# A change to a kernel

A Trainium2 kernel in raw Bass. Each change is traced through the code before it is run; then its result is given, and at the end why.

## The inputs

The reference program's inputs, by name, type and shape:

~~~text
x: float32 [8, 128, 16, 16]
L0_conv_Wq: float32 [128, 128]
L0_conv_bq: float32 [128]
L0_conv_Wk: float32 [128, 128]
L0_conv_bk: float32 [128]
L0_conv_Wv: float32 [128, 128]
L0_conv_bv: float32 [128]
L1_conv_w_in: float32 [256, 128]
L1_conv_b_in: float32 [256]
L1_conv_dw_w: float32 [224, 1, 7, 7]
L1_conv_dw_b: float32 [224]
L1_conv_pw0_w: float32 [64, 32]
L1_conv_pw0_b: float32 [64]
L1_conv_pw1_w: float32 [128, 64]
L1_conv_pw1_b: float32 [128]
L1_conv_w_out: float32 [128, 128]
L1_conv_b_out: float32 [128]
~~~

## The kernel

This version passes the check below.

~~~python
from contextlib import ExitStack
import concourse.bass as bass
from concourse import mybir
F32 = mybir.dt.float32
F32R = mybir.dt.float32r
ALU = mybir.AluOpType
ACT = mybir.ActivationFunctionType
AX_X = mybir.AxisListType.X
C = 128
B, H, W = 8, 16, 16
HW = H * W
NTOK = B * HW
S = 4
GN = 4
K = 7
PAD = K // 2
GC = C // H
PITCH = W + PAD
ROW = 160
BW = B * W
CH = 512
NCH = NTOK // CH
IPC = CH // HW
QUAD = 4
EPS = 1e-5
POOL_CHUNKS = (0, 1, 3)
POOL_RESIDUAL_AT = 3
POOL_RESIDUAL = (1, 2, 3)
ACT_IMAGES = (3, 5, 7)
WARM = (6, 2, 5, 5, 2, 2, 3, 5)
DVE_BLOCKS = [(0, c) for c in range(5, GC)] + [(3, c) for c in range(GC)]
POOL_BLOCKS = [(q, c) for q in (1, 2) for c in range(GC)]
ACT_BLOCKS = [(0, c) for c in range(5)] + [(q, c) for q in (4, 5) for c in range(GC)]
ACT_HEAD = 5
COUT = 16
H0_HI_AT, PW0_AFTER, P0_AT, H1_HI_AT = 8, 12, 14, 18
ROWS = IPC * H + (IPC - 1) * PAD
STACK = PAD + (ROWS + 2 * PAD) * PITCH
OFF_BLOCK = -1e30
DIMS = (C // 4, C // 2, C)
DVE_CH = 32
DVE_AT = DIMS[2] - DVE_CH
MOVED_BY_DVE = (0, 1)
ACCS = 2
PARTS = ((0, 0, 4, 0, 32), (1, 0, 4, 0, 64), (1, 32, 4, 1, 0), (2, 0, DVE_AT // GC, 1, 32))
GROUPS = [(part, j) for part in PARTS for j in range(part[2])]
G0 = [[part[0] for part, _ in GROUPS].index(s) for s in range(3)]
NGR = [[part[0] for part, _ in GROUPS].count(s) for s in range(3)]
NG = sum(NGR)
NQ = NG // QUAD
EARLY = [("wq", C), ("wk", C), ("wv", C), ("ident", C), ("offmask", C), ("blk", GC),
         ("bq", 1), ("bk", 1), ("bv", 1), ("b_inA", 1), ("b_inB", 1), ("pw0_b", 1), ("pw1_b", 1),
         ("b_out", 1), ("eps", 1), ("dw_b", NG)]
LATE = [("dve_taps", K * K), ("dve_bias", 1), ("w_in", 2 * C), ("pw0", DIMS[1]), ("pw1", C), ("w_out", C)]
def columns(layout):
    at, out = 0, {}
    for name, n in layout:
        out[name] = (at, at + n)
        at += n
    return out, at
E_COL, E_N = columns(EARLY)
L_COL, L_N = columns(LATE)
def build(nc, x, gavg, early, late, taps, out):
    with ExitStack() as ctx:
        def sb(name, shape, dt=F32):
            return ctx.enter_context(nc.sbuf_tensor(name, shape, dt))
        def sem(name):
            return ctx.enter_context(nc.semaphore(name))
        x_sb = sb("x_sb", [C, B, H, W])
        x1 = sb("x1", [C, B, H, W])
        x1n = sb("x1n", [C, B, HW])
        g_sb = sb("g_sb", [C, C])
        e_sb = sb("e_sb", [C, E_N])
        l_sb = sb("l_sb", [C, L_N])
        taps_sb = sb("taps_sb", [C, NG, K, H])
        toep = sb("toep", [C, NG, K, GC, H])
        abcA = sb("abcA", [C, H, ROW])
        abcB = sb("abcB", [C, H, ROW])
        cin = sb("cin", [C, NG, ROW])
        cout = x1n[:, :, :].rearrange("p b n -> p (b n)").rearrange("p (g n) -> p g n", n=BW)
        dw = [sb("dw0", [C, H, BW]),
              x_sb[:, :, :, :].rearrange("p b h w -> p (b h w)").rearrange("p (h n) -> p h n", h=H),
              sb("dw2", [C, H, BW])]
        abcU = sb("abcU", [C, NCH, STACK])
        stack = sb("stack", [C, STACK])
        acc = sb("acc", [C, ACCS, ROWS, W])
        summed = sb("summed", [C, IPC, HW])
        p0 = abcA[:, :, :].rearrange("p h r -> p (h r)")[0:DIMS[1], 0:NTOK].rearrange("p (k h n) -> p k h n", k=NCH, h=H)
        dwU = abcU[:, :, :].rearrange("p k n -> p (k n)")[:, 0:NTOK].rearrange(
            "p (b h w) -> p b h w", b=B, h=H)
        parts = sb("parts", [C, H, BW], F32R)
        pw0_hi, pw0_lo = (sb(n, [2 * DIMS[0], DIMS[1]], F32R) for n in ("pw0_hi", "pw0_lo"))
        pw1_hi, pw1_lo = (sb(n, [2 * DIMS[1], C], F32R) for n in ("pw1_hi", "pw1_lo"))
        room = [[t[:, :, :].rearrange("p h n -> p (h n)"), 0] for t in (dw[0], dw[2])]
        def tmp(*shape):
            n = 1
            for d in shape:
                n *= d
            r = next(r for r in room if r[1] + n <= NTOK)
            at, r[1] = r[1], r[1] + n
            names = "abc"[:len(shape)]
            dims = {m: d for m, d in zip(names, shape)}
            return r[0][:, at:at + n].rearrange(f"p ({' '.join(names)}) -> p {' '.join(names)}", **dims)
        st = sb("st", [C, B, 6])
        colsum = tmp(B, H, S)
        sums = tmp(2, B, H)
        pairs = tmp(len(POOL_CHUNKS) * IPC, HW // 2)
        dev = sb("dev", [C, B, 2])
        dev2 = sb("dev2", [C, B, 2])
        vpart = sb("vpart", [C, B, 2])
        std = sb("std", [C, B])
        warm = sb("warm", [C, 3])
        a1 = sb("a1", [C, B])
        centred = tmp(2, B, H)
        normed = tmp(2, B, H)
        q_sb = tmp(C)
        k_sb = tmp(C)
        v_sb = tmp(C)
        score = tmp(C)
        nmax = sb("nmax", [C, 1])
        probs = tmp(C)
        rsum = sb("rsum", [C, 1])
        rinv = sb("rinv", [C, 1])
        pnorm = tmp(C)
        pT = tmp(C)
        o_sb = tmp(B, H)
        mdiff = sb("mdiff", [C, B])
        msum = sb("msum", [C, B])
        m2 = sb("m2", [C, B])
        rcen = tmp(B, H)
        rsq = sb("rsq", [C, B])
        within = sb("within", [C, B])
        vbias = sb("vbias", [C, 1])
        xrow = tmp(B, H)
        yrow = tmp(B, H)
        ysum = sb("ysum", [C, B])
        yd = tmp(B, H)
        yd2 = tmp(B, H)
        yq = sb("yq", [C, B])
        v2 = sb("v2", [C, B])
        std2 = sb("std2", [C, B])
        mean2 = sb("mean2", [C, B])
        a2 = sb("a2", [C, B])
        b2 = sb("b2", [C, B])
        bank = [ctx.enter_context(nc.psum_tensor(f"bank{i}", [C, CH], F32)) for i in range(8)]
        conv_bank = [bank[4], bank[5], bank[6]]
        psM, psV = bank[6], bank[7]
        psQ, psK, psVt, psS = bank[0], bank[1], bank[2], bank[3]
        psP, psO = bank[4], bank[0]
        unread = bank[5]
        def ecol(name, rows=C):
            a, b = E_COL[name]
            return e_sb[0:rows, a:b]
        def lcol(name, rows=C):
            a, b = L_COL[name]
            return l_sb[0:rows, a:b]
        x_in = [sem(f"x_in{i}") for i in range(NCH)]
        gavg_in, early_in, late_in = sem("gavg_in"), sem("early_in"), sem("late_in")
        taps_in = [sem(f"taps_in{i}") for i in range(3)]
        pairs_done, colsum_pool = sem("pairs_done"), sem("colsum_pool")
        stats_done, mean_ps, vpart_done, var_ps = sem("stats_done"), sem("mean_ps"), sem("vpart_done"), sem("var_ps")
        std_done, std2_done = sem("std_done"), sem("std2_done")
        normed_done, qk_ps, v_ps, q_done, k_done, v_done = (
            sem("normed_done"), sem("qk_ps"), sem("v_ps"), sem("q_done"), sem("k_done"), sem("v_done"))
        score_ps, score_done, exp_done, pnorm_done = sem("score_ps"), sem("score_done"), sem("exp_done"), sem("pnorm_done")
        pT_ps, pT_done, o_ps = sem("pT_ps"), sem("pT_done"), sem("o_ps")
        ysum_done, mean2_ps, v2_done, var2_ps = sem("ysum_done"), sem("mean2_ps"), sem("v2_done"), sem("var2_ps")
        affine_done, vbias_done = sem("affine_done"), sem("vbias_done")
        x1n_dve, x1n_act = sem("x1n_dve"), sem("x1n_act")
        inA_ps, inB_ps, inA_done, inB_done = sem("inA_ps"), sem("inB_ps"), sem("inA_done"), sem("inB_done")
        toep_dve, toep_pool, toep_act = sem("toep_dve"), sem("toep_pool"), sem("toep_act")
        inU_done, stack_in, tap_step, stack_done, stack_back = (
            sem("inU_done"), sem("stack_in"), sem("tap_step"), sem("stack_done"), sem("stack_back"))
        moved_dve, moved_act = sem("moved_dve"), sem("moved_act")
        p0_done, h1_hi_done, h1_lo_done = sem("p0_done"), sem("h1_hi_done"), sem("h1_lo_done")
        pw0_hi_done, pw1_hi_done, pw_lo_done = sem("pw0_hi_done"), sem("pw1_hi_done"), sem("pw_lo_done")
        h0_hi_done, h0_lo_done = sem("h0_hi_done"), sem("h0_lo_done")
        o_done, x1_pool, x1_biased = sem("o_done"), sem("x1_pool"), sem("x1_biased")
        cin_in = [sem(f"cin_in{g}") for g in range(NG)]
        conv_ps, conv_done = sem("conv_ps"), sem("conv_done")
        dw_in = [sem(f"dw_in{i}") for i in range(3)]
        h0_done, pw0_ps, h1_done, pw1_ps, h2_done, out_ps = (
            sem("h0_done"), sem("pw0_ps"), sem("h1_done"), sem("pw1_ps"), sem("h2_done"), sem("out_ps"))
        y_done = [sem("y_act"), sem("y_dve")]
        stored = sem("stored")
        dve_step = sem("dve_step")
        pads_done = sem("pads_done")
        x1n_need = []
        for k in range(NCH):
            upto = range((k + 1) * IPC)
            x1n_need.append((len([b for b in upto if b not in ACT_IMAGES]), len([b for b in upto if b in ACT_IMAGES])))
        def inner(t):
            return t[:, :, PAD:PAD + B * PITCH].rearrange("p h (b s) -> p b h s", s=PITCH)[:, :, :, 0:W]
        def pair(t, k):
            return t[:, :, k * IPC * W:(k + 1) * IPC * W]
        def channels(tile, first, g):
            (_, _, n, _, _), j = GROUPS[g]
            return tile[first + j:first + j + n * (GC - 1) + 1:n, :, :]
        def send_back(queue, g):
            stage, first = GROUPS[g][0][0:2]
            queue.dma_start(channels(dw[stage], first, g), cout[:, g % COUT, :]).then_inc(dw_in[stage], 16)
        def pw0_out(k):
            return bank[k][0:DIMS[1], :]
        def image(t, b):
            return t[:, :, b * W:(b + 1) * W]
        def last_out(b):
            i, at = ((4 + b // IPC, b % IPC * HW) if b < B // 2 else ((6, 7, 0, 1)[b - B // 2], 0))
            return bank[i][:, at:at + HW].rearrange("p (h w) -> p h w", h=H)
        def move_back(copy, k, done):
            copy(pair(dw[2][DVE_AT:C], k).rearrange("p h (b w) -> p b h w", w=W),
                 dwU[DVE_AT:C, k * IPC:(k + 1) * IPC]).then_inc(done, 1)
        def take_first_bits(k, s):
            return nc.scalar.copy(pair(parts, k)[0:DIMS[s]], pair(dw[s][0:DIMS[s]], k))
        def take_last_bits(k, s):
            return nc.gpsimd.tensor_tensor(pair(parts, k)[DIMS[s]:2 * DIMS[s]], pair(dw[s][0:DIMS[s]], k),
                                           pair(parts, k)[0:DIMS[s]].bitcast(F32), ALU.subtract)
        def cout_free(eng, g):
            if g >= COUT:
                s = GROUPS[g - COUT][0][0]
                eng.wait_ge(dw_in[s], 16 * NGR[s])
        def wait_matrices(eng, q):
            for blocks, done in ((DVE_BLOCKS, toep_dve), (POOL_BLOCKS, toep_pool), (ACT_BLOCKS, toep_act)):
                if any(b[0] == q for b in blocks):
                    eng.wait_ge(done, 1 + max(i for i, b in enumerate(blocks) if b[0] == q))
        def matrices_at(q, c):
            at = slice(q * QUAD, (q + 1) * QUAD)
            return toep[:, at, :, c, :], taps_sb[:, at], ecol("blk")[:, c:c + 1]
        block = ctx.enter_context(nc.Block())
        @block.sync
        def _(sp):
            for k in range(NCH):
                sp.dma_start(x_sb[:, k * IPC:(k + 1) * IPC, :, :].rearrange("c b h w -> c b (h w)"),
                             x[k * IPC:(k + 1) * IPC].rearrange("b c h w -> c b (h w)")).then_inc(x_in[k], 16)
            sp.dma_start(e_sb[:, :], early).then_inc(early_in, 16)
            for s in range(3):
                sp.dma_start(taps_sb[:, G0[s]:G0[s] + NGR[s]], taps[:, G0[s]:G0[s] + NGR[s]]).then_inc(taps_in[s], 16)
            sp.dma_start(l_sb[:, :], late).then_inc(late_in, 16)
            sp.wait_ge(pads_done, 1)
            for g in range(NG):
                tile, first = GROUPS[g][0][3:5]
                sp.wait_ge((inA_done, inB_done)[tile], NCH)
                sp.dma_start(cin[:, g, :], channels((abcA, abcB)[tile], first, g)).then_inc(cin_in[g], 16)
                if g == 0:
                    sp.wait_ge(inU_done, NCH)
                    sp.dma_start(stack[:, :], abcU[DVE_AT:C, :, :]).then_inc(stack_in, 16)
            for g in range(G0[1], NG):
                if g == NG - 2:
                    sp.wait_ge(stack_done, 1)
                    sp.dma_start(dwU[DVE_AT:C].rearrange("p b h w -> p (b h w)"),
                                 summed[:, :, :].rearrange("p b n -> p (b n)")).then_inc(stack_back, 16)
                sp.wait_ge(conv_done, g + 1)
                send_back(sp, g)
            for first, end, done, n in [(0, 2, 0, 1), (2, 4, 0, 2), (4, 6, 1, 2), (6, 8, 1, 4)]:
                sp.wait_ge(y_done[done], n)
                sp.dma_start(out[first:end].rearrange("b c h w -> c b (h w)"),
                             x1[:, first:end].rearrange("c b h w -> c b (h w)")).then_inc(stored, 16)
            sp.wait_ge(stored, 16 * 4)
        @block.gpsimd
        def _(pool):
            for n, k in enumerate(POOL_CHUNKS):
                im, half = slice(k * IPC, (k + 1) * IPC), slice(n * IPC, (n + 1) * IPC)
                pool.wait_ge(x_in[k], 16)
                xs = x_sb[:, im].rearrange("p b h w -> p (b h w)").rearrange("p (n s) -> p n s", s=2)
                nc.gpsimd.tensor_tensor(pairs[:, half], xs[:, :, 0], xs[:, :, 1], ALU.add).then_inc(pairs_done, 1)
                pool.wait_ge(pairs_done, n + 1)
                ps = pairs[:, half].rearrange("p b n -> p (b n)").rearrange("p (n s) -> p n s", s=2)
                nc.gpsimd.tensor_tensor(colsum[:, im].rearrange("p b h v -> p (b h v)"), ps[:, :, 0], ps[:, :, 1],
                                        ALU.add).then_inc(colsum_pool, 1)
            nc.gpsimd.memset(abcA[:, :, :], 0.0)
            nc.gpsimd.memset(abcB[:, :, :], 0.0)
            nc.gpsimd.memset(abcU[:, :, :], 0.0).then_inc(pads_done, 1)
            pool.wait_ge(early_in, 16)
            for n, (q, c) in enumerate(POOL_BLOCKS):
                if n == POOL_RESIDUAL_AT:
                    pool.wait_ge(o_done, 1)
                    for k in POOL_RESIDUAL:
                        im = slice(k * IPC, (k + 1) * IPC)
                        nc.gpsimd.tensor_tensor(
                            x1[:, im].rearrange("p b h w -> p (b h) w"), x_sb[:, im].rearrange("p b h w -> p (b h) w"),
                            o_sb[:, im].rearrange("p b h -> p (b h)").unsqueeze(2).to_broadcast([C, IPC * H, W]),
                            ALU.add).then_inc(x1_pool, 1)
                pool.wait_ge(taps_in[1], 16)
                block_at, taps_at, mask = matrices_at(q, c)
                nc.gpsimd.tensor_scalar(block_at, taps_at, mask, 1.0, ALU.mult, ALU.mult).then_inc(toep_pool, 1)
            pool.wait_ge(x1n_dve, B - len(ACT_IMAGES))
            pool.wait_ge(x1n_act, len(ACT_IMAGES))
            pool.wait_ge(x1_pool, len(POOL_RESIDUAL))
            for k in range(NCH):
                im = slice(k * IPC, (k + 1) * IPC)
                nc.gpsimd.tensor_scalar(x1[:, im], x1[:, im], ecol("b_out"), 1.0, ALU.add, ALU.mult
                                        ).then_inc(x1_biased, 1)
            for whole, hi, lo, hi_done in ((lcol("pw0", 2 * DIMS[0]), pw0_hi, pw0_lo, pw0_hi_done),
                                           (lcol("pw1"), pw1_hi, pw1_lo, pw1_hi_done)):
                pool.wait_ge(hi_done, 1)
                nc.gpsimd.tensor_tensor(lo[:, :], whole, hi[:, :].bitcast(F32), ALU.subtract).then_inc(pw_lo_done, 1)
            for g in range(G0[1]):
                pool.wait_ge(conv_done, g + 1)
                send_back(pool, g)
            pool.wait_ge(dw_in[0], 16 * NGR[0])
            pool.wait_ge(inA_done, NCH)
            for k in range(NCH):
                at = pair(dw[0][0:DIMS[0]], k).rearrange("p h (b w) -> p b h w", w=W)
                nc.gpsimd.tensor_tensor(at, inner(abcA)[0:DIMS[0], k * IPC:(k + 1) * IPC], at, ALU.mult
                                        ).then_inc(h0_done, 1)
            for k in range(NCH):
                pool.wait_ge(h0_hi_done, k + 1)
                take_last_bits(k, 0).then_inc(h0_lo_done, 1)
            pool.wait_ge(dw_in[1], 16 * NGR[1])
            for k in range(NCH):
                pool.wait_ge(p0_done, k + 1)
                at = pair(dw[1][0:DIMS[1]], k)
                nc.gpsimd.tensor_tensor(at, p0[:, k], at, ALU.mult).then_inc(h1_done, 1)
            for k in range(NCH):
                pool.wait_ge(h1_hi_done, k + 1)
                take_last_bits(k, 1).then_inc(h1_lo_done, 1)
        @block.scalar
        def _(act):
            act.dma_start(g_sb[:, :], gavg).then_inc(gavg_in, 16)
            act.wait_ge(gavg_in, 16)
            nc.scalar.activation(warm[:, 0:1], g_sb[:, 0:1], ACT.Sqrt)
            act.wait_ge(early_in, 16)
            act.wait_ge(var_ps, 1)
            nc.scalar.activation(std[:, :], psV[:, 0:B], ACT.Sqrt, bias=ecol("eps")).then_inc(std_done, 1)
            nc.scalar.activation(warm[:, 1:2], g_sb[:, 0:1], ACT.Exp)
            act.wait_ge(qk_ps, 1)
            nc.scalar.activation(q_sb[:, :], psQ[:, 0:C], ACT.Identity, bias=ecol("bq")).then_inc(q_done, 1)
            act.wait_ge(score_done, 1)
            nc.scalar.activation(probs[:, :], score[:, :], ACT.Exp, bias=nmax[:, :], accum_out=rsum[:, :]
                                 ).then_inc(exp_done, 1)
            act.wait_ge(v_ps, 1)
            nc.scalar.copy(v_sb[:, :], psVt[:, 0:C]).then_inc(v_done, 1)
            nc.scalar.activation(warm[:, 2:3], g_sb[:, 0:1], ACT.Sqrt)
            act.wait_ge(taps_in[2], 16)
            todo = list(ACT_BLOCKS)
            def next_matrices():
                block_at, taps_at, mask = matrices_at(*todo.pop(0))
                nc.scalar.activation(block_at, taps_at, ACT.Copy, scale=mask).then_inc(toep_act, 1)
            for _ in range(ACT_HEAD):
                next_matrices()
            act.wait_ge(var2_ps, 1)
            nc.scalar.activation(std2[:, :], psV[:, 0:B], ACT.Sqrt, bias=ecol("eps"), scale=8.0 / (GN * HW)
                                 ).then_inc(std2_done, 1)
            act.wait_ge(affine_done, 1)
            for b in ACT_IMAGES:
                if b // IPC in POOL_RESIDUAL:
                    act.wait_ge(x1_pool, POOL_RESIDUAL.index(b // IPC) + 1)
                nc.scalar.activation(x1n[:, b, :], x1[:, b, :, :].rearrange("p h w -> p (h w)"), ACT.Identity,
                                     bias=b2[:, b:b + 1], scale=a2[:, b:b + 1]).then_inc(x1n_act, 1)
            act.wait_ge(pads_done, 1)
            for k in range(NCH):
                act.wait_ge(inA_ps, k + 1)
                nc.scalar.activation(inner(abcA)[0:DVE_AT, k * IPC:(k + 1) * IPC],
                                     bank[k][0:DVE_AT, :].rearrange("p (b h w) -> p b h w", b=IPC, h=H),
                                     ACT.Identity, bias=ecol("b_inA", DVE_AT)).then_inc(inA_done, 1)
            for k in range(NCH):
                act.wait_ge(inB_ps, k + 1)
                nc.scalar.activation(inner(abcB)[:, k * IPC:(k + 1) * IPC],
                                     bank[4 + k][:, :].rearrange("p (b h w) -> p b h w", b=IPC, h=H),
                                     ACT.Identity, bias=ecol("b_inB")).then_inc(inB_done, 1)
            nc.scalar.copy(pw0_hi[:, :], lcol("pw0", 2 * DIMS[0])).then_inc(pw0_hi_done, 1)
            nc.scalar.copy(pw1_hi[:, :], lcol("pw1")).then_inc(pw1_hi_done, 1)
            act.wait_ge(inB_ps, NCH)
            for g in range(NG):
                cout_free(act, g)
                act.wait_ge(conv_ps, g + 1)
                nc.scalar.activation(cout[:, g % COUT, :], conv_bank[g % 3][:, 0:BW], ACT.Identity,
                                     bias=ecol("dw_b")[:, g:g + 1]).then_inc(conv_done, 1)
                if todo:
                    next_matrices()
                if g - H0_HI_AT in range(NCH):
                    k = g - H0_HI_AT
                    act.wait_ge(h0_done, k + 1)
                    take_first_bits(k, 0).then_inc(h0_hi_done, 1)
                if g - P0_AT in range(NCH):
                    k = g - P0_AT
                    act.wait_ge(pw0_ps, k + 1)
                    nc.scalar.activation(p0[:, k], pw0_out(k).rearrange("p (h n) -> p h n", h=H),
                                         ACT.Identity, bias=ecol("pw0_b", DIMS[1])).then_inc(p0_done, 1)
                if g - H1_HI_AT in range(NCH):
                    k = g - H1_HI_AT
                    act.wait_ge(h1_done, k + 1)
                    take_first_bits(k, 1).then_inc(h1_hi_done, 1)
            act.wait_ge(stack_back, 16)
            for k in range(NCH):
                if k not in MOVED_BY_DVE:
                    move_back(nc.scalar.copy, k, moved_act)
            for k in range(NCH // 2):
                act.wait_ge(out_ps, (k + 1) * IPC)
                nc.scalar.copy(x1[:, k * IPC:(k + 1) * IPC].rearrange("p b h w -> p (b h w)"), bank[4 + k][:, :]
                               ).then_inc(y_done[0], 1)
        @block.vector
        def _(dve):
            steps = [0]
            def link(ins):
                steps[0] += 1
                ins.then_inc(dve_step, 1)
                dve.wait_ge(dve_step, steps[0])
            for k in range(NCH):
                dve.wait_ge(x_in[k], 16)
                for b in range(k * IPC, (k + 1) * IPC):
                    nc.vector.bn_stats(st[:, b, :], x_sb[:, b, :, :].rearrange("p h w -> p (h w)")
                                       ).then_inc(stats_done, 1)
            def column_sums(k):
                im = slice(k * IPC, (k + 1) * IPC)
                return nc.vector.tensor_reduce(
                    colsum[:, im], x_sb[:, im].rearrange("p b h (v s) -> p b h v s", s=S), AX_X, ALU.add)
            column_sums(2)
            dve.wait_ge(stats_done, B)
            dve.wait_ge(mean_ps, 1)
            link(nc.vector.tensor_tensor(dev[:, :, :], st[:, :, 1:6:3],
                                         psM[:, 0:B].unsqueeze(2).to_broadcast([C, B, 2]), ALU.subtract))
            link(nc.vector.tensor_tensor(dev2[:, :, :], dev[:, :, :], dev[:, :, :], ALU.mult))
            nc.vector.scalar_tensor_tensor(vpart[:, :, :], st[:, :, 2:6:3], 2.0 / HW, dev2[:, :, :],
                                           ALU.mult, ALU.add).then_inc(vpart_done, 1)
            dve.wait_ge(colsum_pool, len(POOL_CHUNKS))
            link(nc.vector.tensor_reduce(
                sums[:, 0, :, :], colsum[:, :, :, :].rearrange("p b (u s) v -> p (b u) v s", s=S), AX_X, ALU.add))
            def centre(half):
                return nc.vector.scalar_tensor_tensor(
                    centred[:, half, :, :], sums[:, half, :, :], 1.0 / H,
                    psM[:, 0:B].unsqueeze(2).to_broadcast([C, B, H]), ALU.mult, ALU.subtract)
            def normalise(half):
                nc.vector.tensor_tensor(normed[:, half, :, :], centred[:, half, :, :],
                                        a1[:, :].unsqueeze(2).to_broadcast([C, B, H]), ALU.mult
                                        ).then_inc(normed_done, 1)
            link(centre(0))
            dve.wait_ge(std_done, 1)
            link(nc.vector.reciprocal(a1[:, :], std[:, :]))
            normalise(0)
            link(nc.vector.tensor_reduce(sums[:, 1, :, :], colsum[:, :, :, :], AX_X, ALU.add))
            dve.wait_ge(early_in, 16)
            dve.wait_ge(qk_ps, 2)
            nc.vector.tensor_scalar(k_sb[:, :], psK[:, 0:C], ecol("bk"), None, ALU.add).then_inc(k_done, 1)
            link(centre(1))
            dve.wait_ge(score_ps, 1)
            link(nc.vector.scalar_tensor_tensor(score[:, :], psS[:, 0:C], float(C) ** -0.5, ecol("offmask"),
                                                ALU.mult, ALU.add))
            nc.vector.tensor_reduce(nmax[:, :], score[:, :], AX_X, ALU.max, negate=True).then_inc(score_done, 1)
            normalise(1)
            nc.vector.tensor_tensor(mdiff[:, :], st[:, :, 1], st[:, :, 4], ALU.subtract)
            nc.vector.tensor_tensor(msum[:, :], st[:, :, 1], st[:, :, 4], ALU.add)
            nc.vector.tensor_tensor(m2[:, :], st[:, :, 2], st[:, :, 5], ALU.add)
            nc.vector.tensor_scalar(vbias[:, :], ecol("bv"), float(W), None, ALU.mult).then_inc(vbias_done, 1)
            dve.wait_ge(exp_done, 1)
            link(nc.vector.reciprocal(rinv[:, :], rsum[:, :]))
            nc.vector.tensor_scalar(pnorm[:, :], probs[:, :], rinv[:, :], None, ALU.mult).then_inc(pnorm_done, 1)
            link(nc.vector.tensor_tensor(mdiff[:, :], mdiff[:, :], mdiff[:, :], ALU.mult))
            nc.vector.scalar_tensor_tensor(m2[:, :], mdiff[:, :], HW / 4.0, m2[:, :], ALU.mult, ALU.add)
            link(nc.vector.scalar_tensor_tensor(rcen[:, :, :], msum[:, :].unsqueeze(2).to_broadcast([C, B, H]),
                                                -W / 2.0, sums[:, 1, :, :], ALU.mult, ALU.add))
            link(nc.vector.tensor_tensor(rcen[:, :, :], rcen[:, :, :], rcen[:, :, :], ALU.mult))
            dve.wait_ge(pT_ps, 1)
            nc.vector.tensor_copy(pT[:, :], psP[:, 0:C]).then_inc(pT_done, 1)
            nc.vector.tensor_reduce(rsq[:, :], rcen[:, :, :], AX_X, ALU.add)
            dve.wait_ge(vbias_done, 1)
            link(nc.vector.tensor_scalar(xrow[:, :, :], sums[:, 1, :, :], 1.0 / W, vbias[:, :], ALU.mult, ALU.add))
            link(nc.vector.scalar_tensor_tensor(within[:, :], rsq[:, :], -1.0 / W, m2[:, :], ALU.mult, ALU.add))
            nc.vector.tensor_scalar(within[:, :], within[:, :], 0.0, None, ALU.max)
            dve.wait_ge(o_ps, 1)
            link(nc.vector.scalar_tensor_tensor(yrow[:, :, :].rearrange("p b h -> p (b h)"), psO[:, 0:C], float(W),
                                                xrow[:, :, :].rearrange("p b h -> p (b h)"), ALU.mult, ALU.add))
            nc.vector.tensor_reduce(ysum[:, :], yrow[:, :, :], AX_X, ALU.add).then_inc(ysum_done, 1)
            nc.vector.tensor_scalar(o_sb[:, :, :].rearrange("p b h -> p (b h)"), psO[:, 0:C], ecol("bv"),
                                    float(W), ALU.add, ALU.mult).then_inc(o_done, 1)
            dve.wait_ge(o_done, 1)
            def residual(k):
                im = slice(k * IPC, (k + 1) * IPC)
                return nc.vector.tensor_tensor(
                    x1[:, im].rearrange("p b h w -> p (b h) w"), x_sb[:, im].rearrange("p b h w -> p (b h) w"),
                    o_sb[:, im].rearrange("p b h -> p (b h)").unsqueeze(2).to_broadcast([C, IPC * H, W]), ALU.add)
            dve.wait_ge(mean2_ps, 1)
            link(nc.vector.scalar_tensor_tensor(yd[:, :, :], psM[:, 0:B].unsqueeze(2).to_broadcast([C, B, H]),
                                                -8.0 / (GN * H), yrow[:, :, :], ALU.mult, ALU.add))
            link(nc.vector.tensor_tensor(yd2[:, :, :], yd[:, :, :], yd[:, :, :], ALU.mult))
            link(nc.vector.tensor_reduce(yq[:, :], yd2[:, :, :], AX_X, ALU.add))
            nc.vector.scalar_tensor_tensor(v2[:, :], yq[:, :], float(W), within[:, :], ALU.mult, ALU.add
                                           ).then_inc(v2_done, 1)
            nc.vector.tensor_scalar(mean2[:, :], psM[:, 0:B], 8.0 / (GN * H), None, ALU.mult)
            link(residual(0))
            dve.wait_ge(std2_done, 1)
            link(nc.vector.reciprocal(a2[:, :], std2[:, :]))
            nc.vector.scalar_tensor_tensor(b2[:, :], psM[:, 0:B], -8.0 / (GN * H), a2[:, :],
                                           ALU.mult, ALU.mult).then_inc(affine_done, 1)
            for b in range(B):
                if b // IPC in POOL_RESIDUAL:
                    dve.wait_ge(x1_pool, POOL_RESIDUAL.index(b // IPC) + 1)
                if b not in ACT_IMAGES:
                    nc.vector.tensor_scalar(x1n[:, b, :], x1[:, b, :, :].rearrange("p h w -> p (h w)"),
                                            mean2[:, b:b + 1], a2[:, b:b + 1], ALU.subtract, ALU.mult
                                            ).then_inc(x1n_dve, 1)
            dve.wait_ge(pads_done, 1)
            for k in range(NCH):
                dve.wait_ge(inA_ps, k + 1)
                at = abcU[DVE_AT:C, k, PAD + PAD * PITCH:PAD + PAD * PITCH + W]
                at = bass.AP(at.tensor, at.offset, [at.ap[0], [(H + PAD) * PITCH, IPC], [PITCH, H], [1, W]])
                nc.vector.tensor_scalar(at, bank[k][DVE_AT:C, :].rearrange("p (b h w) -> p b h w", b=IPC, h=H),
                                        ecol("b_inA")[DVE_AT:C], None, ALU.add).then_inc(inU_done, 1)
            for q, c in DVE_BLOCKS:
                dve.wait_ge(taps_in[0 if q == 0 else 2], 16)
                block_at, taps_at, mask = matrices_at(q, c)
                nc.vector.tensor_scalar(block_at, taps_at, mask, None, ALU.mult).then_inc(toep_dve, 1)
            dve.wait_ge(late_in, 16)
            dve.wait_ge(stack_in, 16)
            for n in range(K * K):
                at = stack[:, n // K * PITCH + n % K:n // K * PITCH + n % K + 1]
                src = bass.AP(at.tensor, at.offset, [at.ap[0], [PITCH, ROWS], [1, W]])
                dst = acc[:, n % ACCS, :, :]
                tap = lcol("dve_taps")[:, n:n + 1]
                if n == 0:
                    ins = nc.vector.tensor_scalar(dst, src, tap, lcol("dve_bias"), ALU.mult, ALU.add)
                elif n < ACCS:
                    ins = nc.vector.tensor_scalar(dst, src, tap, None, ALU.mult)
                else:
                    if (n - ACCS) % (ACCS - 1) == 0:
                        dve.wait_ge(tap_step, n - 1)
                    ins = nc.vector.scalar_tensor_tensor(dst, src, tap, dst, ALU.mult, ALU.add)
                ins.then_inc(tap_step, 1)
            dve.wait_ge(tap_step, K * K)
            halves = []
            for n in range(ACCS):
                at = acc[:, n, 0, :]
                halves.append(bass.AP(at.tensor, at.offset, [at.ap[0], [(H + PAD) * W, IPC], [1, HW]]))
            nc.vector.tensor_tensor(summed[:, :, :], halves[0], halves[1], ALU.add).then_inc(stack_done, 1)
            dve.wait_ge(stack_back, 16)
            for k in MOVED_BY_DVE:
                move_back(nc.vector.tensor_copy, k, moved_dve)
            dve.wait_ge(dw_in[2], 16 * NGR[2])
            dve.wait_ge(moved_dve, len(MOVED_BY_DVE))
            for b in range(B):
                if b // IPC not in MOVED_BY_DVE:
                    dve.wait_ge(moved_act, NCH - len(MOVED_BY_DVE))
                dve.wait_ge(pw1_ps, b // IPC + 1)
                nc.vector.scalar_tensor_tensor(
                    image(dw[2], b), image(bank[b // IPC][:, :].rearrange("p (h n) -> p h n", h=H), b % IPC),
                    ecol("pw1_b"), image(dw[2], b), ALU.add, ALU.mult).then_inc(h2_done, 1)
            dve.wait_ge(x1_biased, NCH)
            for b in range(B // 2, B):
                dve.wait_ge(out_ps, b + 1)
                nc.vector.tensor_tensor(x1[:, b], x1[:, b], last_out(b), ALU.add).then_inc(y_done[1], 1)
        @block.tensor
        def _(pe):
            mm = nc.tensor.matmul
            gavg = g_sb[:, :]
            def keep_warm(n):
                for _ in range(n):
                    mm(unread[:, 0:C], gavg, gavg, start=True, stop=True)
            pe.wait_ge(gavg_in, 16)
            keep_warm(WARM[0])
            pe.wait_ge(stats_done, B)
            mm(psM[:, 0:B], gavg, st[:, :, 1], start=True, stop=False)
            mm(psM[:, 0:B], gavg, st[:, :, 4], start=False, stop=True).then_inc(mean_ps, 1)
            keep_warm(WARM[1])
            pe.wait_ge(vpart_done, 1)
            mm(psV[:, 0:B], gavg, vpart[:, :, 0], start=True, stop=False)
            mm(psV[:, 0:B], gavg, vpart[:, :, 1], start=False, stop=True).then_inc(var_ps, 1)
            keep_warm(WARM[2])
            pe.wait_ge(early_in, 16)
            pe.wait_ge(normed_done, 1)
            mm(psQ[:, 0:C], ecol("wq"), normed[:, 0, :, :], start=True, stop=True).then_inc(qk_ps, 1)
            mm(psK[:, 0:C], ecol("wk"), normed[:, 0, :, :], start=True, stop=True).then_inc(qk_ps, 1)
            pe.wait_ge(q_done, 1)
            pe.wait_ge(k_done, 1)
            mm(psS[:, 0:C], q_sb[:, :], k_sb[:, :], start=True, stop=True).then_inc(score_ps, 1)
            keep_warm(WARM[3])
            pe.wait_ge(normed_done, 2)
            mm(psVt[:, 0:C], normed[:, 1, :, :], ecol("wv"), start=True, stop=True).then_inc(v_ps, 1)
            keep_warm(WARM[4])
            pe.wait_ge(pnorm_done, 1)
            nc.tensor.transpose(psP[:, 0:C], pnorm[:, :], ecol("ident")).then_inc(pT_ps, 1)
            pe.wait_ge(pT_done, 1)
            pe.wait_ge(v_done, 1)
            mm(psO[:, 0:C], v_sb[:, :], pT[:, :], start=True, stop=True).then_inc(o_ps, 1)
            keep_warm(WARM[5])
            pe.wait_ge(ysum_done, 1)
            mm(psM[:, 0:B], gavg, ysum[:, :], start=True, stop=True).then_inc(mean2_ps, 1)
            keep_warm(WARM[6])
            pe.wait_ge(v2_done, 1)
            mm(psV[:, 0:B], gavg, v2[:, :], start=True, stop=True).then_inc(var2_ps, 1)
            keep_warm(WARM[7])
            pe.wait_ge(late_in, 16)
            for k in range(NCH):
                pe.wait_ge(x1n_dve, x1n_need[k][0])
                if x1n_need[k][1]:
                    pe.wait_ge(x1n_act, x1n_need[k][1])
                mm(bank[k][:, :], lcol("w_in")[:, 0:C], x1n[:, k * IPC:(k + 1) * IPC, :], start=True, stop=True
                   ).then_inc(inA_ps, 1)
            for k in range(NCH):
                mm(bank[4 + k][:, :], lcol("w_in")[:, C:2 * C], x1n[:, k * IPC:(k + 1) * IPC, :],
                   start=True, stop=True).then_inc(inB_ps, 1)
            for g in range(NG):
                pe.wait_ge(cin_in[g], 16)
                if g % QUAD == 0:
                    wait_matrices(pe, g // QUAD)
                if g < 3:
                    pe.wait_ge(inB_done, g + 1)
                else:
                    pe.wait_ge(conv_done, g - 2)
                for kx in range(K):
                    rows = cin[:, g, 0:ROW - ROW % PITCH].rearrange("p (b s) -> p b s", s=PITCH)
                    src = bass.AP(rows.tensor, rows.offset + kx, [rows.ap[0], [PITCH, B], [1, W]])
                    last = mm(conv_bank[g % 3][:, 0:BW], toep[:, g, kx, :, :], src,
                              start=(kx == 0), stop=(kx == K - 1))
                last.then_inc(conv_ps, 1)
                if g == PW0_AFTER:
                    pe.wait_ge(pw_lo_done, 2)
                    for k in range(NCH):
                        pe.wait_ge(h0_lo_done, k + 1)
                        mm(pw0_out(k), pw0_lo[:, :], pair(parts, k)[0:2 * DIMS[0]], start=True, stop=False)
                        mm(pw0_out(k), pw0_hi[:, :], pair(parts, k)[0:2 * DIMS[0]], start=False, stop=True
                           ).then_inc(pw0_ps, 1)
            for k in range(NCH):
                pe.wait_ge(h1_lo_done, k + 1)
                mm(bank[k][:, :], pw1_lo[:, :], pair(parts, k), start=True, stop=False)
                mm(bank[k][:, :], pw1_hi[:, :], pair(parts, k), start=False, stop=True).then_inc(pw1_ps, 1)
            pe.wait_ge(conv_done, NG)
            pe.wait_ge(x1_biased, NCH)
            for k in range(NCH // 2):
                mm(bank[4 + k][:, :], ecol("ident"), x1[:, k * IPC:(k + 1) * IPC].rearrange("p b h w -> p (b h w)"),
                   start=True, stop=False)
            for b in range(B):
                pe.wait_ge(h2_done, b + 1)
                mm(last_out(b), lcol("w_out"), image(dw[2], b), start=(b >= B // 2),
                   stop=(b >= B // 2 or b % IPC == IPC - 1)).then_inc(out_ps, 1)
def kernel(**inputs):
    import numpy as np
    import concourse.bacc as bacc
    from concourse.bass_utils import run_bass_kernel_spmd
    a = {k: np.ascontiguousarray(v) for k, v in inputs.items()}
    L0 = {k[8:]: v for k, v in a.items() if k.startswith("L0_conv_")}
    L1 = {k[8:]: v for k, v in a.items() if k.startswith("L1_conv_")}
    p = np.arange(C)
    same_group = (p[:, None] // GN == p[None, :] // GN)
    same_image = (p[:, None] // H == p[None, :] // H)
    early = np.zeros((C, E_N), np.float32)
    late = np.zeros((C, L_N), np.float32)
    def put(pack, cols, name, block):
        lo, hi = cols[name]
        pack[:block.shape[0], lo:lo + block.shape[1]] = block
    gavg = np.where(same_group, np.float32(1 / 8), np.float32(0))
    put(early, E_COL, "eps", np.full((C, 1), EPS, np.float32))
    put(early, E_COL, "ident", np.eye(C, dtype=np.float32))
    put(early, E_COL, "offmask", np.where(same_image, np.float32(0), np.float32(OFF_BLOCK)))
    put(early, E_COL, "blk", (p[:, None] // H == np.arange(GC)[None, :]).astype(np.float32))
    in_order = np.concatenate([np.arange(0, DVE_AT), np.arange(2 * C - DVE_CH, 2 * C),
                               np.arange(DVE_AT, 2 * C - DVE_CH)])
    w_in, b_in = L1["w_in"][in_order], L1["b_in"][in_order]
    for name, w in (("wq", L0["Wq"]), ("wk", L0["Wk"]), ("wv", L0["Wv"])):
        put(early, E_COL, name, w.T)
    for name, v in (("bq", L0["bq"]), ("bk", L0["bk"]), ("bv", L0["bv"]), ("b_inA", b_in[:C]),
                    ("b_inB", b_in[C:]), ("pw0_b", L1["pw0_b"]), ("pw1_b", L1["pw1_b"]),
                    ("b_out", L1["b_out"])):
        put(early, E_COL, name, v[:, None])
    for name, w in (("w_in", w_in), ("pw0", np.concatenate([L1["pw0_w"]] * 2, axis=1)), ("pw1", np.concatenate([L1["pw1_w"]] * 2, axis=1)), ("w_out", L1["w_out"])):
        put(late, L_COL, name, w.T)
    lo = E_COL["dw_b"][0]
    taps = np.zeros((GC, H, NG, K, H), np.float32)
    for g, ((stage, first, n, _, _), j) in enumerate(GROUPS):
        chan = sum(DIMS[:stage]) + first + j + n * np.arange(GC)
        early[:, lo + g] = np.repeat(L1["dw_b"][chan], H)
        for row_out in range(H):
            for row_in in range(max(0, row_out - PAD), min(H, row_out + PAD + 1)):
                taps[:, row_in, g, :, row_out] = L1["dw_w"][chan, 0, row_in - row_out + PAD, :]
    taps = taps.reshape(C, NG, K, H)
    first = sum(DIMS[:2]) + DVE_AT
    put(late, L_COL, "dve_taps", np.repeat(L1["dw_w"][first:first + DVE_CH, 0].reshape(DVE_CH, K * K), NCH, axis=0))
    put(late, L_COL, "dve_bias", np.repeat(L1["dw_b"][first:first + DVE_CH, None], NCH, axis=0))
    arrays = {"x": a["x"], "gavg": gavg, "early": early, "late": late, "taps": taps}
    nc = bacc.Bacc("TRN2", target_bir_lowering=False, num_devices=1)
    args = [nc.dram_tensor(f"in_{n}", v.shape, F32, kind="ExternalInput").ap() for n, v in arrays.items()]
    out = nc.dram_tensor("out_0", (B, C, H, W), F32, kind="ExternalOutput").ap()
    build(nc, *args, out)
    r = run_bass_kernel_spmd(nc, [{f"in_{n}": v for n, v in arrays.items()}], core_ids=[0])
    return r.results[0]["out_0"]
~~~

## The check

Each version is built for the chip and then run in the instruction-level simulator with its race detector on. The run must end, and the outputs must be finite and agree with the reference within bounds. A version can fail by a data race, a semaphore race, a deadlock, NaN or inf, wrong values, a read of memory that it has not written, or a refusal by the build. The simulator fills memory that was never written with NaN and refuses most reads of bytes that still belong to an earlier tile.

## Change 1, to the kernel above

~~~diff
--- before.py
+++ after.py
@@ -28,12 +28,13 @@
 POOL_RESIDUAL = (1, 2, 3)
 ACT_IMAGES = (3, 5, 7)
 WARM = (6, 2, 5, 5, 2, 2, 3, 5)
-DVE_BLOCKS = [(0, c) for c in range(5, GC)] + [(3, c) for c in range(GC)]
+DVE_BLOCKS = [(0, c) for c in range(5, GC)] + [(3, c) for c in range(6)]
 POOL_BLOCKS = [(q, c) for q in (1, 2) for c in range(GC)]
-ACT_BLOCKS = [(0, c) for c in range(5)] + [(q, c) for q in (4, 5) for c in range(GC)]
+ACT_BLOCKS = [(0, c) for c in range(5)] + [(3, c) for c in range(6, GC)] + [(q, c) for q in (4, 5) for c in range(GC)]
 ACT_HEAD = 5
 COUT = 16
-H0_HI_AT, PW0_AFTER, P0_AT, H1_HI_AT = 8, 12, 14, 18
+H0_TWICE_AT = 9
+H0_HI_AT, PW0_AFTER, P0_AT, H1_HI_AT = 6, 14, 15, 17
 ROWS = IPC * H + (IPC - 1) * PAD
 STACK = PAD + (ROWS + 2 * PAD) * PITCH
 OFF_BLOCK = -1e30
@@ -89,7 +90,8 @@
         dwU = abcU[:, :, :].rearrange("p k n -> p (k n)")[:, 0:NTOK].rearrange(
             "p (b h w) -> p b h w", b=B, h=H)
         parts = sb("parts", [C, H, BW], F32R)
-        pw0_hi, pw0_lo = (sb(n, [2 * DIMS[0], DIMS[1]], F32R) for n in ("pw0_hi", "pw0_lo"))
+        parts0 = parts[:, :, :].rearrange("p h n -> p (h n)").rearrange("p (k n) -> p k n", k=NCH)
+        pw0_parts = sb("pw0_parts", [C, DIMS[1]], F32R)
         pw1_hi, pw1_lo = (sb(n, [2 * DIMS[1], C], F32R) for n in ("pw1_hi", "pw1_lo"))
         room = [[t[:, :, :].rearrange("p h n -> p (h n)"), 0] for t in (dw[0], dw[2])]
         def tmp(*shape):
@@ -172,8 +174,9 @@
         inU_done, stack_in, tap_step, stack_done, stack_back = (
             sem("inU_done"), sem("stack_in"), sem("tap_step"), sem("stack_done"), sem("stack_back"))
         moved_dve, moved_act = sem("moved_dve"), sem("moved_act")
+        h0_twice = [sem("h0_twice_01"), sem("h0_twice_23")]
         p0_done, h1_hi_done, h1_lo_done = sem("p0_done"), sem("h1_hi_done"), sem("h1_lo_done")
-        pw0_hi_done, pw1_hi_done, pw_lo_done = sem("pw0_hi_done"), sem("pw1_hi_done"), sem("pw_lo_done")
+        pw_hi_done, pw_lo_done = sem("pw_hi_done"), sem("pw_lo_done")
         h0_hi_done, h0_lo_done = sem("h0_hi_done"), sem("h0_lo_done")
         o_done, x1_pool, x1_biased = sem("o_done"), sem("x1_pool"), sem("x1_biased")
         cin_in = [sem(f"cin_in{g}") for g in range(NG)]
@@ -199,8 +202,6 @@
         def send_back(queue, g):
             stage, first = GROUPS[g][0][0:2]
             queue.dma_start(channels(dw[stage], first, g), cout[:, g % COUT, :]).then_inc(dw_in[stage], 16)
-        def pw0_out(k):
-            return bank[k][0:DIMS[1], :]
         def image(t, b):
             return t[:, :, b * W:(b + 1) * W]
         def last_out(b):
@@ -209,11 +210,13 @@
         def move_back(copy, k, done):
             copy(pair(dw[2][DVE_AT:C], k).rearrange("p h (b w) -> p b h w", w=W),
                  dwU[DVE_AT:C, k * IPC:(k + 1) * IPC]).then_inc(done, 1)
+        def parts_of(k, s):
+            return parts0[:, k].rearrange("p (h n) -> p h n", h=H) if s == 0 else pair(parts, k)
         def take_first_bits(k, s):
-            return nc.scalar.copy(pair(parts, k)[0:DIMS[s]], pair(dw[s][0:DIMS[s]], k))
+            return nc.scalar.copy(parts_of(k, s)[0:DIMS[s]], pair(dw[s][0:DIMS[s]], k))
         def take_last_bits(k, s):
-            return nc.gpsimd.tensor_tensor(pair(parts, k)[DIMS[s]:2 * DIMS[s]], pair(dw[s][0:DIMS[s]], k),
-                                           pair(parts, k)[0:DIMS[s]].bitcast(F32), ALU.subtract)
+            return nc.gpsimd.tensor_tensor(parts_of(k, s)[DIMS[s]:2 * DIMS[s]], pair(dw[s][0:DIMS[s]], k),
+                                           parts_of(k, s)[0:DIMS[s]].bitcast(F32), ALU.subtract)
         def cout_free(eng, g):
             if g >= COUT:
                 s = GROUPS[g - COUT][0][0]
@@ -236,13 +239,17 @@
                 sp.dma_start(taps_sb[:, G0[s]:G0[s] + NGR[s]], taps[:, G0[s]:G0[s] + NGR[s]]).then_inc(taps_in[s], 16)
             sp.dma_start(l_sb[:, :], late).then_inc(late_in, 16)
             sp.wait_ge(pads_done, 1)
+            def send_stack(k):
+                sp.wait_ge(inU_done, k + 1)
+                sp.dma_start(stack[k:k + NCH * (DVE_CH - 1) + 1:NCH, :], abcU[DVE_AT:C, k, :]).then_inc(stack_in, 16)
+            for k in range(NCH - 1):
+                send_stack(k)
             for g in range(NG):
                 tile, first = GROUPS[g][0][3:5]
                 sp.wait_ge((inA_done, inB_done)[tile], NCH)
                 sp.dma_start(cin[:, g, :], channels((abcA, abcB)[tile], first, g)).then_inc(cin_in[g], 16)
                 if g == 0:
-                    sp.wait_ge(inU_done, NCH)
-                    sp.dma_start(stack[:, :], abcU[DVE_AT:C, :, :]).then_inc(stack_in, 16)
+                    send_stack(NCH - 1)
             for g in range(G0[1], NG):
                 if g == NG - 2:
                     sp.wait_ge(stack_done, 1)
@@ -250,6 +257,12 @@
                                  summed[:, :, :].rearrange("p b n -> p (b n)")).then_inc(stack_back, 16)
                 sp.wait_ge(conv_done, g + 1)
                 send_back(sp, g)
+                if g - H0_TWICE_AT in range(NCH // 2):
+                    n = g - H0_TWICE_AT
+                    sp.wait_ge(h0_lo_done, 2 * n + 2)
+                    sp.dma_start(parts0[C // 2:C, 2 * n:2 * n + 2].bitcast(F32),
+                                 parts0[0:C // 2, 2 * n:2 * n + 2].bitcast(F32)
+                                 ).then_inc(h0_twice[n], 16)
             for first, end, done, n in [(0, 2, 0, 1), (2, 4, 0, 2), (4, 6, 1, 2), (6, 8, 1, 4)]:
                 sp.wait_ge(y_done[done], n)
                 sp.dma_start(out[first:end].rearrange("b c h w -> c b (h w)"),
@@ -289,10 +302,13 @@
                 im = slice(k * IPC, (k + 1) * IPC)
                 nc.gpsimd.tensor_scalar(x1[:, im], x1[:, im], ecol("b_out"), 1.0, ALU.add, ALU.mult
                                         ).then_inc(x1_biased, 1)
-            for whole, hi, lo, hi_done in ((lcol("pw0", 2 * DIMS[0]), pw0_hi, pw0_lo, pw0_hi_done),
-                                           (lcol("pw1"), pw1_hi, pw1_lo, pw1_hi_done)):
-                pool.wait_ge(hi_done, 1)
-                nc.gpsimd.tensor_tensor(lo[:, :], whole, hi[:, :].bitcast(F32), ALU.subtract).then_inc(pw_lo_done, 1)
+            pool.wait_ge(pw_hi_done, 2)
+            pool.wait_ge(x1_biased, NCH)
+            nc.gpsimd.tensor_tensor(pw0_parts[C // 2:C, :], lcol("pw0", C // 2), pw0_parts[0:C // 2, :].bitcast(F32),
+                                    ALU.subtract).then_inc(pw_lo_done, 1)
+            pool.wait_ge(pw_lo_done, 1)
+            nc.gpsimd.tensor_tensor(pw1_lo[:, :], lcol("pw1"), pw1_hi[:, :].bitcast(F32), ALU.subtract
+                                    ).then_inc(pw_lo_done, 1)
             for g in range(G0[1]):
                 pool.wait_ge(conv_done, g + 1)
                 send_back(pool, g)
@@ -302,14 +318,17 @@
                 at = pair(dw[0][0:DIMS[0]], k).rearrange("p h (b w) -> p b h w", w=W)
                 nc.gpsimd.tensor_tensor(at, inner(abcA)[0:DIMS[0], k * IPC:(k + 1) * IPC], at, ALU.mult
                                         ).then_inc(h0_done, 1)
+            pool.wait_ge(h0_done, NCH)
             for k in range(NCH):
                 pool.wait_ge(h0_hi_done, k + 1)
                 take_last_bits(k, 0).then_inc(h0_lo_done, 1)
+            pool.wait_ge(h0_lo_done, NCH)
             pool.wait_ge(dw_in[1], 16 * NGR[1])
             for k in range(NCH):
                 pool.wait_ge(p0_done, k + 1)
                 at = pair(dw[1][0:DIMS[1]], k)
                 nc.gpsimd.tensor_tensor(at, p0[:, k], at, ALU.mult).then_inc(h1_done, 1)
+            pool.wait_ge(h1_done, NCH)
             for k in range(NCH):
                 pool.wait_ge(h1_hi_done, k + 1)
                 take_last_bits(k, 1).then_inc(h1_lo_done, 1)
@@ -357,8 +376,8 @@
                 nc.scalar.activation(inner(abcB)[:, k * IPC:(k + 1) * IPC],
                                      bank[4 + k][:, :].rearrange("p (b h w) -> p b h w", b=IPC, h=H),
                                      ACT.Identity, bias=ecol("b_inB")).then_inc(inB_done, 1)
-            nc.scalar.copy(pw0_hi[:, :], lcol("pw0", 2 * DIMS[0])).then_inc(pw0_hi_done, 1)
-            nc.scalar.copy(pw1_hi[:, :], lcol("pw1")).then_inc(pw1_hi_done, 1)
+            nc.scalar.copy(pw0_parts[0:C // 2, :], lcol("pw0", C // 2)).then_inc(pw_hi_done, 1)
+            nc.scalar.copy(pw1_hi[:, :], lcol("pw1")).then_inc(pw_hi_done, 1)
             act.wait_ge(inB_ps, NCH)
             for g in range(NG):
                 cout_free(act, g)
@@ -371,11 +390,11 @@
                     k = g - H0_HI_AT
                     act.wait_ge(h0_done, k + 1)
                     take_first_bits(k, 0).then_inc(h0_hi_done, 1)
-                if g - P0_AT in range(NCH):
-                    k = g - P0_AT
-                    act.wait_ge(pw0_ps, k + 1)
-                    nc.scalar.activation(p0[:, k], pw0_out(k).rearrange("p (h n) -> p h n", h=H),
-                                         ACT.Identity, bias=ecol("pw0_b", DIMS[1])).then_inc(p0_done, 1)
+                if g - P0_AT in range(NCH // 2):
+                    for k in (2 * (g - P0_AT), 2 * (g - P0_AT) + 1):
+                        act.wait_ge(pw0_ps, k + 1)
+                        nc.scalar.activation(p0[:, k], bank[k][0:DIMS[1], :].rearrange("p (h n) -> p h n", h=H),
+                                             ACT.Identity, bias=ecol("pw0_b", DIMS[1])).then_inc(p0_done, 1)
                 if g - H1_HI_AT in range(NCH):
                     k = g - H1_HI_AT
                     act.wait_ge(h1_done, k + 1)
@@ -500,7 +519,7 @@
                 block_at, taps_at, mask = matrices_at(q, c)
                 nc.vector.tensor_scalar(block_at, taps_at, mask, None, ALU.mult).then_inc(toep_dve, 1)
             dve.wait_ge(late_in, 16)
-            dve.wait_ge(stack_in, 16)
+            dve.wait_ge(stack_in, NCH * 16)
             for n in range(K * K):
                 at = stack[:, n // K * PITCH + n % K:n // K * PITCH + n % K + 1]
                 src = bass.AP(at.tensor, at.offset, [at.ap[0], [PITCH, ROWS], [1, W]])
@@ -604,9 +623,8 @@
                 if g == PW0_AFTER:
                     pe.wait_ge(pw_lo_done, 2)
                     for k in range(NCH):
-                        pe.wait_ge(h0_lo_done, k + 1)
-                        mm(pw0_out(k), pw0_lo[:, :], pair(parts, k)[0:2 * DIMS[0]], start=True, stop=False)
-                        mm(pw0_out(k), pw0_hi[:, :], pair(parts, k)[0:2 * DIMS[0]], start=False, stop=True
+                        pe.wait_ge(h0_twice[k // 2], 16)
+                        mm(bank[k][0:DIMS[1], :], pw0_parts[:, :], parts0[:, k], start=True, stop=True
                            ).then_inc(pw0_ps, 1)
             for k in range(NCH):
                 pe.wait_ge(h1_lo_done, k + 1)
~~~

### Trace

1. The hunks, in order.
- Constants: `DVE_BLOCKS` keeps (3,0..5); `ACT_BLOCKS` gains (3,6),(3,7); new `H0_TWICE_AT`=9; the four step constants become 6, 14, 15, 17.
- Buffers: `parts0` is a chunk-major view of `parts`; `pw0_parts` [128,64] F32R replaces `pw0_hi` and `pw0_lo`.
- Semaphores: `h0_twice` (two) is added, and `pw_hi_done` replaces two.
- Helpers: `pw0_out` goes; `parts_of` selects the layout by stage.
- SP: the stack load becomes four DMAs, three of them before the `cin` loads; two copies `parts0[0:64]` to `parts0[64:128]` are added.
- Pool: low halves of the weights are rewritten, and extra waits are added.
- ACT: weight copies, and `p0` in two trips. DVE: `stack_in` at 64. PE: one matmul per chunk for pw0.

2. Constants. GC=8, DIMS=(32,64,128), DVE_AT=96, NG=4+4+4+12=24, G0=[0,4,12], NGR=[4,8,12]. SBUF changes by -512+256 bytes per partition, so space shrinks. Semaphores grow by one from roughly a hundred.

3. Are the matrices of quad 3 ready and complete? `DVE_BLOCKS` has 3+6=9 entries, and `wait_matrices(pe, 3)` waits `toep_dve`>=9. `ACT_BLOCKS` has 5+2+16=23; (3,6),(3,7) sit at 5 and 6, so `toep_act`>=7 is waited. After `ACT_HEAD`=5, block 5+g follows conv copy g: quad 3 is ready after g=1 and needed at g=12; quad 4 ends at index 14, after g=9, needed at 16; quad 5 ends at index 22, after g=17, needed at 20. ACT waited `taps_in[2]`, which carries groups 12..23. The two engines write different c columns of `toep`. All eight blocks are covered.

4. The stack load. `stack[k:k+125:4, :]` takes partitions k, k+4, .., k+124; for k=3 the slice ends at 128. The old copy put (channel c, chunk k) on row 4c+k, and `np.repeat(..., NCH)` expects the same. Each source `abcU[96:128, k, :]` is [32, STACK]. SP waits `pads_done` and `inU_done`>=k+1, so padding and data precede it; DVE writing chunk k+1 meanwhile touches other columns. Four DMAs share `stack_in`, but DVE waits for the total, 64. The Trainium skill's DMA page warns that intermediate values of a shared semaphore say nothing; only the full total is used here.

5. Can the early waits on SP deadlock? `inU_done` 3 needs DVE, which needs `inA_ps` from PE, which needs x1n. None needs `cin` or `stack`. Then `cin[0]` and the last stack load follow. DVE's long tap loop comes after its matrices, so PE's `toep_dve` wait is met without SP.

6. Did any wait vanish for PSUM? DVE reads `bank[k][96:128]` in the inU copies, and PE later writes `bank[k][0:64]` and then all of it. SP still waits `inU_done` 4 before it issues `cin[1]`, and PE waits `cin_in[1]`, so the reads are ordered before both. ACT's `inA` reads of banks 0..3 precede every `conv_done`, which PE waits on from g=3.

7. Weights. ACT writes `pw0_parts[0:64]` from `lcol("pw0", 64)`, the transposed weight stacked twice (32+32 rows). Pool waits `pw_hi_done`>=2, exactly both copies, and writes rows 64..127 as whole minus rounded. GpSimd may write SBUF, and both inputs start at partition 0. `l_sb` has landed, because ACT is behind `inA_ps` and PE waited `late_in`. PE waits `pw_lo_done` 2, so both halves and `pw1_lo` are finished.

8. Data for pw0. For s=0, `parts_of` gives [128,16,32] over 512 contiguous elements, the shape of `pair(dw[0], k)`. Rows 0..31 become the high bits of h0, rows 32..63 the low bits; the DMA repeats both at 64..127. Against weights [hi;hi;lo;lo] the product is hi·hi + hi·lo + lo·hi + lo·lo, the same four terms as the two former matmuls. K=128 and N=512 fit one bank; the column order is (h, n), which the `p0` read unpacks with h=H. `start=True, stop=True` makes each a full group.

9. Is the new copy legal? The Trainium skill's DMA page ties casting to GpSimd and says that a float32r destination always casts. Both sides are `.bitcast(F32)`, so the SP DMA is F32 to F32. Its bytes were already rounded by ACT and Pool writes to F32R. Source and destination rows are disjoint. Whether the builder objects to an F32-typed writer in front of an F32R matmul is not shown by the printed lines, so some risk remains.

10. Ordering of the copy. n=0 runs at SP g=9 with `h0_lo_done`>=2, n=1 at g=10 with >=4. Pool's low-bit write k waited `h0_hi_done` k+1, so high bits are covered as well. ACT may still write chunk 3, and Pool chunks 2 and 3, during n=0, in other columns of `parts0`. PE waits `h0_twice[k // 2]` at 16, one DMA per semaphore.

11. Is the overwrite of `parts` by stage 1 safe? `pair(parts, k)` crosses all four `parts0` chunks, so every pw0 matmul must end first. ACT waits `pw0_ps` 1,2 at g=15 and 3,4 at g=16; the first stage-1 write comes at g=17. PE had waited both copies, so their reads and writes are over too. Pool's rows 64..127 follow `h1_hi_done`. Ordered.

12. `p0` overlays `abcA`. Its first write is at ACT g=15. ACT waited `h0_done` 4 at g=9, covering Pool's reads, and `conv_ps` 8 covers the `cin` loads from `abcA`, groups 0..7. Pool reads `p0` behind `p0_done`; `pw1` rewrites banks 0..3 only after `h1_lo_done`, behind ACT's reads.

13. Progress round the loop. ACT g=6 needs `h0_done` 1: Pool sends groups 0..3 after `conv_done` 4, then multiplies. ACT g=6..9 feeds `h0_hi_done` 1..4; Pool feeds SP at g=9,10. PE computes conv 14 and signals `conv_ps` 15 before waiting for the copies, so ACT reaches g=15 without pw0. SP's sends of groups 4..11 complete `dw_in[1]`=128, needed by Pool and by `cout_free` at g=20; SP at 9 and 10 waits only on work of ACT g<=9. ACT g=17 waits `h1_done` 1, which needs `p0_done` 1 from g=15 and `dw_in[1]`. Pool's added `wait_ge(h1_done, NCH)` needs `p0_done` 4 from g=16, before ACT's g=18 work. No cycle appears.

14. Pool's other added waits (`h0_done` 4, `h0_lo_done` 4, `x1_biased` 4, `pw_lo_done` 1) name Pool's own earlier increments, so they are always met.

15. Weighing. No fault emerges. The riskiest access is stage 1's rewrite of `parts` in another layout; `act.wait_ge(pw0_ps, k + 1)` reaching 4 at g=16, before `H1_HI_AT`=17, closes it. The residual doubt is the F32-typed DMA in front of an F32R matmul. The version is expected to pass.

Verdict before the run: it passes the check (chance of passing: 87 in 100).

### Result

The version passed the check.

## Why change 1 passed

A near version failed with a data race:

~~~text
RaceCondition: Serialization hazard (Pool instruction with Q7 core 4 writing SBUF partitions 64-79 then Pool instruction with Q7 core 0 writing SBUF partitions 64-79): the earlier instruction is Pool instruction #37 and engine Pool is only synchronized with Pool instructions through #20 when the current instruction issues; two Q7 cores both reading, or both writing, the same 16 SBUF partitions at the same time can corrupt data and hang the Pool engine (seen on trn2 hardware). Make the Pool engine wait for the earlier instruction's completion before it issues the current one.
Earlier instruction:
[cut]
~~~

From that version to this one:

~~~diff
--- before.py
+++ after.py
@@ -304,6 +304,8 @@
                                         ).then_inc(x1_biased, 1)
             pool.wait_ge(pw_hi_done, 2)
+            pool.wait_ge(x1_biased, NCH)
             nc.gpsimd.tensor_tensor(pw0_parts[C // 2:C, :], lcol("pw0", C // 2), pw0_parts[0:C // 2, :].bitcast(F32),
                                     ALU.subtract).then_inc(pw_lo_done, 1)
+            pool.wait_ge(pw_lo_done, 1)
             nc.gpsimd.tensor_tensor(pw1_lo[:, :], lcol("pw1"), pw1_hi[:, :].bitcast(F32), ALU.subtract
                                     ).then_inc(pw_lo_done, 1)
@@ -317,7 +319,9 @@
                 nc.gpsimd.tensor_tensor(at, inner(abcA)[0:DIMS[0], k * IPC:(k + 1) * IPC], at, ALU.mult
                                         ).then_inc(h0_done, 1)
+            pool.wait_ge(h0_done, NCH)
             for k in range(NCH):
                 pool.wait_ge(h0_hi_done, k + 1)
                 take_last_bits(k, 0).then_inc(h0_lo_done, 1)
+            pool.wait_ge(h0_lo_done, NCH)
             pool.wait_ge(dw_in[1], 16 * NGR[1])
             for k in range(NCH):
@@ -325,4 +329,5 @@
                 at = pair(dw[1][0:DIMS[1]], k)
                 nc.gpsimd.tensor_tensor(at, p0[:, k], at, ALU.mult).then_inc(h1_done, 1)
+            pool.wait_ge(h1_done, NCH)
             for k in range(NCH):
                 pool.wait_ge(h1_hi_done, k + 1)
~~~

The riskiest place is the Pool write of `pw0_parts[C // 2:C, :]`, whose output starts at partition 64. The Q7 cores are counted from the operand's start, so core 0 writes partitions 64-79 there. The `x1_biased` operations just before cover all 128 partitions from start 0, so core 4 writes 64-79. The skill's GPSIMD page says consecutive Pool instructions are no barrier between cores; the message adds that two cores writing the same 16 partitions at once is a hazard.

`pool.wait_ge(pw_hi_done, 2)` waits only on ACT. `pool.wait_ge(x1_biased, NCH)` closes the gap. The near version lacks it, and its message names core 4 then core 0 on 64-79. Likely #20 is the last residual and #37 the last bias operation: after the last residual come 13 matrix blocks and 4 bias operations, 17 in all with the last bias operation counted, and `x1_pool` was the last Pool self-wait.

The reverse hand-over, core 0 and then core 4 of the full-height `pw1_lo` write, is closed by `pool.wait_ge(pw_lo_done, 1)`. That line alone missing is not run. The other three added waits stand later in Pool's program, so they cannot order the reported pair. The original kernel wrote `pw0_lo` and `pw1_lo` from partition 0, so the core map never shifted at this place.

The trace in hindsight. The forecast was right. Steps 3 to 13 close the matrix, stack, PSUM, layout, overlay and progress risks. One sentence of step 13 is false: SP at 9 and 10 does not wait only on work of ACT g<=9, because at g=10 it first waits `conv_done` 11, which ACT gives at g=10. Its `h0_lo_done` waits rest on ACT g<=9. ACT's g=10 does not wait for that SP step, so the conclusion that there is no cycle stands. The main risk was missed, though: step 7 checked that "both inputs start at partition 0" but did not test the output's start at 64 against the core map. Step 14 shows that `x1_biased` 4 and `pw_lo_done` 1 are met, yet not what they order. Step 15 therefore named another access as riskiest. Step 9 left the builder's view of the F32-typed copy before an F32R matmul open; the pass settles that for the build and the simulator, not for the chip.

To carry over. When a Pool compute instruction's operand moves to a different start partition, map its Q7 cores from that start and check that a wait or an explicit drain on Pool separates it from every earlier or later Pool instruction in which another core also reads, or also writes, the same 16 partitions.
